# A change to a kernel

A Trainium2 kernel in raw Bass. Each change is traced through the code before it is run; then its result is given, and at the end why.

## The inputs

From the reference program:

~~~python
kernel_name = 'mk_macaron_d1_jaxref_r4_d8c627'
~~~

The reference program's inputs, by name, type and shape:

~~~text
L0_attn_resid: float32 [4, 1024, 512]
L0_attn_norm_w: float32 [512]
L0_attn_W_skip: float32 [512, 1024]
L0_attn_W_in: float32 [512, 1024]
L0_attn_conv_w: float32 [4, 1, 1024]
L0_attn_conv_b: float32 [1024]
L0_attn_W_delta_1: float32 [1024, 128]
L0_attn_W_delta_2: float32 [128, 1024]
L0_attn_b_delta_2: float32 [1024]
L0_attn_W_B: float32 [1024, 16]
L0_attn_W_C: float32 [1024, 16]
L0_attn_A_log: float32 [1024, 16]
L0_attn_W_D: float32 [1024]
L0_attn_W_out: float32 [1024, 512]
L0_ffn_W_up: float32 [2048, 512]
L0_ffn_W_gate: float32 [2048, 512]
L0_ffn_W_down: float32 [512, 2048]
~~~

## The kernel

This version passes the check below. Parts that the changes do not touch are left out, as marked.

~~~python
import numpy as np
import concourse.bass as bass
from concourse import mybir
from contextlib import ExitStack
P = 128
D, E, F, N, DD = 512, 1024, 2048, 16, 128
B, L = 4, 1024
TAPS = 4
TOK = B * L
CH = 256
TB = CH // P
NCH = TOK // CH
CPB = L // CH
DB, EB, FB = D // P, E // P, F // P
HE = EB // 2
DB_COLS = DD + 2 * N
STEPS = 2 * N
PAIRS = FB // 2
XSLOTS = 4
EPS = 1e-5
TEPS = 1e-8
QUARTERS = 4
XN_SCALE = 1024.0
# ... lines 24 to 34 left out
FILL_SLOTS = [
    ["T1_0", "T1_1"],
    ["U1_0", "G1_0"],
    ["U1_1", "G1_1"],
    ["U1_2", "G1_2"],
    ["U1_3", "G1_3"],
    ["U1_4", "G1_4"],
    ["U1_5", "G1_5"],
    ["U1_6", "G1_6"],
    ["U1_7", "G1_7"],
    [("DN1_0", 0, 16)],
    [("DN1_1", 0, 16)],
    [],
    ["Tp_0", "Tp_1"],
    [("IN_2", 0, 2)],
    [("IN_3", 0, 2)],
    [("IN_0", 0, 2)],
    [("IN_1", 0, 2)],
# ... lines 53 to 60 stand in the diff
    ["U1_0", "G1_0"],
    ["U1_1", "G1_1"],
    ["U1_2", "G1_2"],
    ["U1_3", "G1_3", "YT_2"],
# ... lines 65 to 67 left out
    [("DN1_0", 0, 3), ("OM_1", 0, 8)],
    ["U1_7", "G1_7"],
    [("DN1_1", 0, 1), ("DN1_0", 3, 9), ("DN1_1", 1, 2)],
    [("DN1_0", 9, 14)],
    ["T2_0", ("DN1_0", 14, 16), ("DN1_1", 2, 5)],
    [("DN1_1", 5, 12), ("SK_0", 0, 1), "T2_1"],
# ... lines 74 to 79 left out
    [("IN_3", 0, 2), ("IN_0", 0, 1), "U2_1"],
    ["YT_0", "YT_1", "G2_1", ("IN_0", 1, 2)],
# ... lines 82 to 85 left out
    ["DT", "D2_0", ("DN2_0", 8, 9)],
    ["D2_1", "U2_6"],
    ["G2_6", "D2_2", "U2_7", "D2_3", "G2_7"],
    [("DN2_0", 9, 11), ("DN2_1", 0, 11), ("DN2_0", 11, 15)],
    [("DN2_0", 15, 16), ("DN2_1", 11, 16)],
# ... lines 91 to 96 stand in the diff
    ["U1_2", "G1_2"],
    ["U1_3", "G1_3"],
    ["U1_4", "G1_4"],
# ... lines 100 to 120 stand in the diff
    ["D2_2", "D2_3"],
    [],
    [],
    [],
# ... lines 125 to 161 left out
PREV = {"YT_2", "YT_3", "OM_0", "OM_1", "T2_0", "T2_1", "DN2_0", "DN2_1"} | UG[2]
THIS = {"SK_0", "SK_1", "SK_2", "SK_3", "YT_0", "YT_1"}
NEXT = {"T1_0", "T1_1", "DN1_0", "DN1_1", "Tp_0", "Tp_1", "IN_0", "IN_1", "IN_2", "IN_3", "DB", "DT", "D2_0", "D2_1", "D2_2", "D2_3"} | UG[1]
PHASES = {"fill": NEXT, "first": THIS | NEXT, "loop": PREV | THIS | NEXT, "last": PREV | THIS, "drain": PREV}
PLAN = {"fill": FILL_SLOTS, "first": FIRST_SLOTS, "loop": LOOP_SLOTS, "last": LAST_SLOTS, "drain": LOOP_SLOTS}
# ... lines 167 to 179 left out
NBANK = 4
DELAY = 4
AHEAD, U_AHEAD = 2, 3
RING = 4
ACTS = 2
POOL_PAIRS = {1: [], 2: []}
# ... lines 186 to 191 stand in the diff
MASK_H = 0
SP_1 = 4
EDGE_STEPS, RSTD_STEPS, RMS_STEPS = 5, 5, 10
def turn(half):
# ... lines 196 to 198 left out
def step_of(ph, i, p):
    c, has = (i, THIS) if p >= DELAY else (i - 1, PREV)
    return (c, (p - DELAY) % STEPS) if has <= PHASES[ph] else None
BEFORE = [("T1_0", "U1_0"), ("T1_1", "U1_0"), ("T2_0", "U2_0"), ("T2_1", "U2_0"), ("G1_7", "T2_0"), ("G1_7", "T2_1"),
          ("G1_7", "DN1_0 end"), ("G1_7", "DN1_1 end"), ("DN1_0 end", "U2_0"), ("DN1_1 end", "U2_0"), ("OM_0 end", "SK_0"),
          ("OM_1 end", "SK_0"), ("OM_0 end", "OM_1 end"), ("SK_1 end", "YT_0"), ("SK_3 end", "Tp_0"), ("SK_3 end", "Tp_1"), ("Tp_0", "IN_2"),
# ... lines 205 to 217 left out
def after(ph, name, lag, s):
    return name in PHASES[ph] and s == USE_OF[ph][name] + lag
# ... lines 220 to 240 left out
JOBS = {(ph, p): [n for n in ORDER[ph] if BANK_OF[ph][n] == p] for ph in PHASES for p in range(NBANK)}
# ... lines 242 to 251 left out
def job_no(ph, i, name):
    p = BANK_OF[ph][name]
    size = {f: len(JOBS[f, p]) for f in PHASES}
    before = JOBS[ph, p].index(name)
    if ph != "fill":
        before += size["fill"]
    if ph == "loop":
        before = before + size["first"] - size["loop"] + size["loop"] * i
    elif ph in ("last", "drain"):
        before += size["first"] + size["loop"] * (NCH - 2) + (size["last"] if ph == "drain" else 0)
    return p, before
# ... lines 263 to 274 left out
    if ph in ("fill", "first"):
# ... lines 276 to 280 left out
    if ph in ("fill", "first"):
# ... lines 282 to 285 left out
def need(eng, sem, value):
    if isinstance(value, int) and value <= 0:
        return
    eng.wait_ge(sem, value)
def macaron_kernel(nc, resid, norm_w, W_skip, W_in, conv_w, conv_b, W_delta_1, W_delta_2, b_delta_2, W_B, W_C,
# ... lines 291 to 295 left out
    x_dram = resid.rearrange("b l d -> (b l) d").rearrange("(c t p) d -> c p t d", t=TB, p=P)
    out_dram = out.rearrange("b l d -> (b l) d").rearrange("(c t p) d -> c p t d", t=TB, p=P)
    ctx = ExitStack()
    with ctx:
# ... lines 300 to 311 left out
        NV = DB + TAPS * EB + 3 * EB
        vrow = sb("vrow", [NV, P])
# ... lines 314 to 319 left out
        ident = sb("ident", [P, P])
# ... lines 321 to 323 left out
        eps_c = sb("eps_c", [P, TB])
        mhalf_c = sb("mhalf_c", [P, TB])
        scale_c = sb("scale_c", [P, TB])
        minus_c = sb("minus_c", [P, TB])
# ... lines 328 to 334 left out
        xs = sb("xs", [P, XSLOTS, TB, D])
        carry = sb("carry", [P, 2, HE, N])
        a0 = sb("a0", [P, 2, HE, N])
# ... lines 338 to 356 left out
        tmp_h = tmp[:, :].rearrange("p (e t) -> p e t", e=HE)
        xr = tmp[:, :].rearrange("p (t d) -> p t d", t=TB)
        ln1 = sb("ln1", [P, HE, CH])
        relu1 = sb("relu1", [P, HE, CH])
        gates = relu1[:, :, :].rearrange("p (g e) t -> p g (e t)", g=GATES)
        xc = sb("xc", [P, EB, CH])
# ... lines 363 to 368 left out
        delta = sb("delta", [P, EB, CH])
# ... lines 370 to 378 left out
        x_loaded, out_stored = sem("x_loaded"), sem("out_stored")
        raw_loaded = [[sem(f"raw{m}_loaded{q}") for q in range(QUARTERS)] for m in range(3)]
        vec_loaded, alog_loaded = sem("vec_loaded"), sem("alog_loaded")
# ... lines 382 to 384 left out
        const_zero, const_ready, dve_const = sem("const_zero"), sem("const_ready"), sem("dve_const")
        abs_ready, asum_ready, asums_ready = sem("abs_ready"), sem("asum_ready"), sem("asums_ready")
        scale_step, gt_ready, q_ready = sem("scale_step"), sem("gt_ready"), sem("q_ready")
        qt_ready, q_saved = sem("qt_ready"), sem("q_saved")
        vec_ready, vcol_ready, vec_step = sem("vec_ready"), sem("vcol_ready"), sem("vec_step")
        a_exp, a_done = sem("a_exp"), sem("a_done")
        bank_ready = [sem(f"bank_ready{p}") for p in range(NBANK)]
        bank_used = [sem(f"bank_used{p}") for p in range(NBANK)]
        ub_step, ub_ready, abar_ready = sem("ub_step"), sem("ub_ready"), sem("abar_ready")
        a0_ready, masked, x0_ready = sem("a0_ready"), sem("masked"), sem("x0_ready")
# ... lines 395 to 399 left out
        ln_stats, ln_moments, xn_ready = sem("ln_stats"), sem("ln_moments"), sem("xn_ready")
        rstd_step, rms_step = sem("rstd_step"), sem("rms_step")
# ... lines 402 to 408 left out
        sp_step, delta_ready, u_ready = sem("sp_step"), sem("delta_ready"), sem("u_ready")
# ... lines 410 to 414 left out
        sums, vecs = bank[free[0]], bank[free[1]]
# ... lines 416 to 421 left out
        def phases(eng, run):
            run("fill", -1)
            run("first", 0)
# ... lines 425 to 428 left out
        def hidden_units(ph, s):
            return [(int(n[1]), int(n[3])) for n in ORDER[ph] if n[0] == "G" and after(ph, n, n in EARLY[ph], s)]
        @block.sync
        def _(sp):
            def load_raw(m, w):
                for q in range(QUARTERS):
# ... lines 435 to 440 stand in the diff
            sp.dma_start(vrow[o:o + TAPS * EB, :], conv_w.rearrange("k o (r p) -> (k o r) p", p=P)).then_inc(vec_loaded, 16)
            o += TAPS * EB
# ... lines 443 to 449 stand in the diff
            sp.dma_start(w_in[:, :, :], W_in.rearrange("(d p) e -> p d e", p=P)).then_inc(win_loaded, 16)
            sp.dma_start(w_db[:, :, 0:DD], W_delta_1.rearrange("(e p) r -> p e r", p=P)).then_inc(wdb_loaded, 16)
            sp.dma_start(w_db[:, :, DD:DD + N], W_B.rearrange("(e p) n -> p e n", p=P)).then_inc(wdb_loaded, 16)
            sp.dma_start(w_db[:, :, DD + N:], W_C.rearrange("(e p) n -> p e n", p=P)).then_inc(wdb_loaded, 16)
            sp.dma_start(w_d2[:, :], W_delta_2).then_inc(wd2_loaded, 16)
            sp.dma_start(w_skip[:, :, :], W_skip.rearrange("(d p) e -> p d e", p=P)).then_inc(wsk_loaded, 16)
            def load_w_out():
                sp.wait_ge(q_saved, ALL_SAVED)
                sp.dma_start(w_out[:, :, :], W_out.rearrange("(e p) d -> p e d", p=P)).then_inc(wout_loaded, 16)
            def load_x(c):
                sp.wait_ge(x_loaded, 16 * c)
                sp.dma_start(xs[:, bass.ds(c % XSLOTS, 1), :, :].rearrange("p s t d -> p (s t) d"),
                             x_dram[bass.ds(c, 1)].rearrange("s p t d -> p (s t) d")).then_inc(x_loaded, 16)
            def store(ph, i):
                for t in range(TB):
                    bk, before = job_no(ph, i, f"DN2_{t}")
                    sp.wait_ge(bank_used[bk], before + 1)
                    sp.sem_inc(sp_go, 1)
# ... lines 468 to 470 left out
                sp.wait_ge(out_stored, 16 * i)
                sp.sem_inc(sp_go, 1)
            def store_b(ph, i):
                c = i + 1
                bk, before = job_no(ph, i, "DT")
                sp.wait_ge(bank_used[bk], before + 1)
                sp.sem_inc(sp_go, 1)
                if not isinstance(c, int) or c:
                    sp.wait_ge(bb_loaded[1], 16 * planes_loaded(c - 1, LOADS - 1))
                    sp.sem_inc(sp_go, 1)
                sp.dma_start(b_dram, bT[:, :]).then_inc(b_stored, 16)
                sp.wait_ge(b_stored, 16 * (c + 1))
                sp.sem_inc(sp_go, 1)
            def load_planes(c, q):
                if not isinstance(c, int) or c or q >= 2:
                    last = max(s for s in range(STEPS) if planes_of(s) == (q - 2) % LOADS)
                    sp.wait_ge(ub_ready, STEPS * (c - (q < 2)) + last + 1)
                    sp.sem_inc(sp_go, 1)
# ... lines 489 to 491 left out
            def run(ph, i):
# ... lines 493 to 495 left out
                if ph in ("first", "loop"):
                    if ph == "first":
                        load_x(2)
                    else:
                        sp.wait_ge(x_loaded, 16 * i + 32)
                        sp.sem_inc(sp_go, 1)
                        with_next = i + 2
                        sp.dma_start(xs[:, bass.ds(with_next % XSLOTS, 1), :, :].rearrange("p s t d -> p (s t) d"),
                                     x_dram[bass.ds(with_next % NCH, 1)].rearrange("s p t d -> p (s t) d")
                                     ).then_inc(x_loaded, 16)
# ... lines 506 to 514 left out
            phases(sp, run)
            sp.wait_ge(out_stored, 16 * NCH)
        @block.gpsimd
        def _(pool):
            def go():
                pool.sem_inc(pool_go, 1)
            pl = nc.gpsimd
            pl.memset(ident[:, :], 0.0).then_inc(const_zero, 1)
            pl.memset(ident16[:, :], 0.0).then_inc(const_zero, 1)
            pl.memset(ones[:, :], 1.0)
            pl.memset(eps_c[:, :], EPS)
            pl.memset(mhalf_c[:, :], -0.5)
            pl.memset(scale_c[:, :], XN_SCALE)
            pl.memset(minus_c[:, :], -1.0)
            pool.wait_ge(const_zero, 2)
            pl.affine_select(out=ident[:, :], in_=ident[:, :], compare_op=ALU.not_equal, fill=1.0, base=0,
                             pattern=[[-1, P]], channel_multiplier=1).then_inc(const_ready, 1)
            pl.affine_select(out=ident16[:, :], in_=ident16[:, :], compare_op=ALU.not_equal, fill=1.0, base=0,
                             pattern=[[-1, P]], channel_multiplier=1).then_inc(const_ready, 1)
            def scan_columns():
                pool.wait_ge(a_exp, 1)
                pl.tensor_scalar(a_neg[:, :, :], a_neg[:, :, :], -1.0, None, ALU.mult).then_inc(a_done, 1)
                pool.wait_ge(dve_const, B + 3)
                pool.wait_ge(vec_step, 2)
            def u_times_b(i, s):
                S, half, n = STEPS * i + s, s // N, state_of(s)
                q = planes_of(s)
# ... lines 542 to 548 stand in the diff
                need(pool, hT_ready, 2 * used + 2)
                need(pool, carry_saved, used + 1)
                go()
                pl.tensor_tensor(h[:, s % RING, :, :], u[:, :, :],
                                 bb[:, planes_of(s) % 2, s % PLANES:s % PLANES + 1, :].broadcast_to([P, HE, CH]),
                                 ALU.mult).then_inc(ub_step, 1)
                need(pool, ub_step, S + 1)
                pl.tensor_tensor(h[:, s % RING, :, 0], h[:, s % RING, :, 0], a0[:, half, :, n], ALU.add).then_inc(ub_ready, 1)
            def first_state(c, half):
                need(pool, a0_ready, 2 * c + half + 1)
                need(pool, masked, 2 * c - 1 + half)
                go()
                pl.tensor_tensor(a0[:, half, :, :], a0[:, half, :, :], carry[:, half, :, :], ALU.mult).then_inc(x0_ready, 1)
            def rstd(ph, i, kind):
                r = RSTD_STEPS * rstd_run(ph, i, kind)
                need(pool, ln_moments, TB * ln_run(ph, i, kind) + TB)
                pl.tensor_tensor(rt[:, 0, :], mv[:, :, 1], eps_c[:, :], ALU.add).then_inc(rstd_step, 1)
                pl.tensor_tensor(rt[:, 6, :], mv[:, :, 0], minus_c[:, :], ALU.mult).then_inc(rstd_step, 1)
                need(pool, rstd_step, r + 2)
                pl.tensor_tensor(rt[:, 1, :], rt[:, 0, :], mhalf_c[:, :], ALU.pow).then_inc(rstd_step, 1)
                need(pool, rstd_step, r + 3)
                pl.tensor_tensor(rt[:, 2, :], rt[:, 1, :], scale_c[:, :], ALU.mult).then_inc(rstd_step, 1)
                need(pool, rstd_step, r + 4)
                pl.tensor_tensor(rt[:, 7, :], rt[:, 6, :], rt[:, 2, :], ALU.mult).then_inc(rstd_step, 1)
            def rms(ph, i):
                k = RMS_STEPS * (i + 1)
                need(pool, ln_moments, TB * ln_run(ph, i, "p") + TB)
                pl.tensor_tensor(rt[:, 0, :], mv[:, :, 1], eps_c[:, :], ALU.add).then_inc(rms_step, 1)
                pl.tensor_tensor(rt[:, 6, :], mv[:, :, 0], minus_c[:, :], ALU.mult).then_inc(rms_step, 1)
                need(pool, rms_step, k + 2)
                pl.tensor_tensor(rt[:, 1, :], rt[:, 0, :], mhalf_c[:, :], ALU.pow).then_inc(rms_step, 1)
                need(pool, rms_step, k + 3)
                pl.tensor_tensor(rt[:, 3, :], rt[:, 1, :], rt[:, 1, :], ALU.mult).then_inc(rms_step, 1)
                pl.tensor_tensor(rt[:, 7, :], rt[:, 6, :], rt[:, 1, :], ALU.mult).then_inc(rms_step, 1)
                need(pool, rms_step, k + 5)
                pl.tensor_tensor(rt[:, 4, :], rt[:, 3, :], mv[:, :, 1], ALU.mult).then_inc(rms_step, 1)
                need(pool, rms_step, k + 6)
                pl.tensor_tensor(rt[:, 3, :], rt[:, 4, :], eps_c[:, :], ALU.add).then_inc(rms_step, 1)
# ... lines 587 to 598 left out
            def softplus(c, half):
                need(pool, sp_step, 4 * (c + 1))
                dd = delta[:, half * HE:(half + 1) * HE, :]
# ... lines 602 to 618 left out
            def add_edges(ph, i, half):
                c = i + 1
                need(pool, edge_step, EDGE_STEPS * (c + 1))
                for q in (2 * half, 2 * half + 1):
                    bk, before = job_no(ph, i, f"IN_{q}")
# ... lines 624 to 630 left out
            def hidden_gate(ph, i, kind, p):
                g = gate_no(ph, i, kind, p)
                for name in (f"U{kind}_{p}", f"G{kind}_{p}"):
                    bk, before = job_no(ph, i, name)
                    need(pool, bank_used[bk], before + 1)
                pl.tensor_tensor(act[:, p % ACTS, :], act[:, p % ACTS, :], gates[:, g % GATES, :],
                                 ALU.mult).then_inc(hidden_gated, 1)
# ... lines 638 to 642 left out
            def u_of(c, half, S):
                need(pool, ub_ready, S)
                need(pool, delta_ready, 2 * c + half + 1)
                need(pool, xc_ready, 2 * c + turn(half) + 1)
                go()
                pl.tensor_tensor(u[:, :, :], delta[:, half * HE:(half + 1) * HE, :],
                                 xc[:, half * HE:(half + 1) * HE, :], ALU.mult).then_inc(u_ready, 1)
            def gated(ph, i, q):
                bk, before = job_no(ph, i, f"YT_{q}")
                need(pool, bank_used[bk], before + 1)
                gate = f"SK_{q}"
                if q < 2:
                    bk, before = job_no(ph, i, gate)
                else:
                    bk, before = job_no(phase_of(i - 1), i - 1, gate)
                need(pool, bank_used[bk], before + 1)
                qb = slice(2 * q, 2 * q + 2)
                pl.tensor_tensor(gz[:, qb, :], xw[:, qb, :], gz[:, qb, :], ALU.mult).then_inc(z_ready, 1)
            def x_times_d(i, half):
                need(pool, z_ready, 4 * i - 2 + 2 * half)
                need(pool, xc_ready, 2 * i + 2)
                go()
                hb = slice(half * HE, (half + 1) * HE)
                pl.tensor_tensor(xw[:, hb, :], xc[:, hb, :], wd[:, hb].unsqueeze(2).broadcast_to([P, HE, CH]),
                                 ALU.mult).then_inc(xw_ready, 1)
# ... lines 668 to 675 stand in the diff
                        u_times_b(*step)
                    if s == MASK_H and "IN_0" in has:
                        edges(i + 1)
                    for half in range(2):
                        if after(ph, f"IN_{2 * half + 1}", 0, s):
                            add_edges(ph, i, half)
                    if after(ph, "OM_1", 0, s):
                        rstd(ph, i, "2")
                    for q in range(QT):
                        if after(ph, f"YT_{q}", 0, s):
# ... lines 686 to 691 left out
                            hidden_gate(ph, i, kind, p)
                        else:
                            hidden_low(ph, i, kind, p)
                    if after(ph, "DN1_1", 0, s):
# ... lines 696 to 704 stand in the diff
                    if scan and s == SP_1 + 2:
                        first_state(i, 1)
# ... lines 707 to 716 stand in the diff
            ac = nc.scalar
            def ready(ph, i, name):
                bk, before = job_no(ph, i, name)
                need(sc, bank_ready[bk], before + 1)
                return bk, bank[bk]
            def x_high(ph, i, kind, k):
                bk, pp = ready(ph, i, f"T{kind}_{k}")
                ac.activation(xh[:, 2 * k:2 * k + 2, :].rearrange("p d t -> p (d t)"), pp, ACT.Copy).then_inc(xh_ready, 1)
            def normalise(ph, i, kind, slot):
                row = 2
                if kind == "p":
                    row = 1
                    need(sc, rms_step, RMS_STEPS * (i + 1) + 5)
                else:
                    need(sc, rstd_step, RSTD_STEPS * rstd_run(ph, i, kind) + 5)
                sc.sem_inc(act_go, 1)
                for t in range(TB):
                    ac.activation(xn[:, t, :], xs[:, slot, t, :], ACT.Identity, scale=rt[:, row, t:t + 1],
                                  bias=rt[:, 7, t:t + 1]).then_inc(xn_ready, 1)
            junk = q_down[:, :, :].rearrange("p f d -> p (f d)").bitcast(f32)
            def sum_abs(m, q):
                sc.wait_ge(raw_loaded[m][q], 16)
                if m or q:
                    sc.wait_ge(abs_ready, QUARTERS * m + q)
                ac.activation(junk, wraw[m][:, q * F:(q + 1) * F], ACT.Abs, accum_out=asum[:, m, q:q + 1]).then_inc(abs_ready, 1)
            def save_q(m, part):
                for b in range(QB):
                    sc.wait_ge(qt_ready, QB * (2 * m + part) + b + 1)
                    ac.activation(qT[m][:, b, part * (F // 2):(part + 1) * (F // 2)], q_banks[b].bitcast(f16), ACT.Copy,
                                  saturate=False).then_inc(q_saved, 1)
            def save_q_down(r):
                for b in range(2):
                    sc.wait_ge(qt_ready, UPGATE_SAVED + 2 * r + b + 1)
# ... lines 750 to 769 stand in the diff
            def exps(i, s):
                S, half, n = STEPS * i + s, s // N, state_of(s)
                if s % N == 0:
                    need(sc, delta_ready, 2 * i + half + 1)
                for r in range(2):
                    need(sc, scanned, 2 * S - 1 + r)
                    for e in range(2):
                        k = half * HE + 2 * r + e
                        ins = ac.activation(abar[r][:, e, 1:], delta[:, k, 1:], ACT.Exp, scale=a_neg[:, k, n:n + 1])
                    ins.then_inc(abar_ready, 1)
            def save_carry(i, s):
                need(sc, scanned, 2 * (STEPS * i + s + 1))
                ac.activation(carry[:, s // N, :, state_of(s)], h[:, s % RING, :, CH - 1], ACT.Copy).then_inc(carry_saved, 1)
            def first_decay(c, half):
# ... lines 784 to 787 left out
                ins.then_inc(a0_ready, 1)
            def tanh_up(ph, i, kind, p):
# ... lines 790 to 792 left out
                ac.activation(act[:, p % ACTS, :], pp, ACT.Tanh, scale=tanh_sc[:, 0:1]).then_inc(tanh_ready, 1)
            def gate_copy(ph, i, kind, p):
# ... lines 795 to 799 left out
                ac.activation(gates[:, g % GATES, :], pp, ACT.Copy, scale=HID_SCALE).then_inc(bank_used[bk], 1)
            def hidden_high(ph, i, kind, p):
                if p in POOL_PAIRS[kind]:
                    need(sc, hidden_gated, gate_no(ph, i, kind, p) + 1)
                else:
                    bk, before = job_no(ph, i, f"G{kind}_{p}")
# ... lines 806 to 808 left out
            def x_norm_T(ph, i, k):
                bk, pp = ready(ph, i, f"Tp_{k}")
                for d in range(2):
                    ins = ac.activation(xrT[:, 2 * k + d, :], pp[:, d * CH:(d + 1) * CH], ACT.Copy,
                                        scale=nw[:, 2 * k + d:2 * k + d + 1])
# ... lines 814 to 834 left out
            def conv_tanh(i, half):
# ... lines 836 to 840 left out
                ac.activation(tmp_h, xc[:, half * HE:(half + 1) * HE, :], ACT.Tanh).then_inc(ctanh_ready, 1)
            def delta_b_c(ph, i):
                need(sc, c_copied, i + 1)
                bk, pp = ready(ph, i, "DB")
                ac.activation(dbn[:, :, :], pp[:, 0:TB * DB_COLS].rearrange("p (t n) -> p t n", t=TB),
                              ACT.Copy).then_inc(bank_used[bk], 1)
            def softplus_in(ph, i, q):
                bk, pp = ready(ph, i, f"D2_{q}")
                pos, mag = (delta, tmp_h) if q < 2 else (relu1, ln1)
                if q == 2:
                    need(sc, hidden_gated, len(POOL_PAIRS[1]) * (i + 2) + len(POOL_PAIRS[2]) * max(i, 0))
                for e in range(2):
                    b, k = 2 * q + e, 2 * (q % 2) + e
# ... lines 854 to 859 stand in the diff
                    bk, before = job_no(ph, i, f"D2_{q}")
                    need(sc, bank_used[bk], before + 1)
                ac.activation(tmp_h, tmp_h, ACT.Exp, scale=-1.0).then_inc(sp_step, 1)
                ac.activation(ln1[:, :, :], ln1[:, :, :], ACT.Exp, scale=-1.0).then_inc(sp_step, 1)
                need(sc, sp_step, 4 * c + 2)
                ac.activation(tmp_h, tmp_h, ACT.Ln, bias=1.0).then_inc(sp_step, 1)
                ac.activation(ln1[:, :, :], ln1[:, :, :], ACT.Ln, bias=1.0).then_inc(sp_step, 1)
            def copy_c(i):
                for t in range(TB):
                    need(sc, y_added[t], STEPS * i)
                ac.activation(ccur[:, :, :], dbn[:, :, DD + N:], ACT.Copy).then_inc(c_copied, 1)
            def rms_scaled(ph, i, slot):
                need(sc, rms_step, RMS_STEPS * (i + 1) + 10)
                sc.sem_inc(act_go, 1)
                for t in range(TB):
                    ins = ac.activation(xr[:, t, :], xs[:, slot, t, :], ACT.Identity, scale=rt[:, 2, t:t + 1],
                                        bias=rt[:, 6, t:t + 1])
                ins.then_inc(xr_ready, 1)
            def delta_b_rows(ph, i):
# ... lines 879 to 881 left out
                ac.activation(bT[:, :], pp[0:N, CH:2 * CH], ACT.Copy).then_inc(bank_used[bk], 1)
            def skip_tanh(ph, i, q):
                bk, pp = ready(ph, i, f"SK_{q}")
                ac.activation(gz[:, 2 * q:2 * q + 2, :].rearrange("p e t -> p (e t)"), pp, ACT.Tanh,
                              scale=0.5).then_inc(gtanh_ready, 1)
            def run(ph, i):
                has = PHASES[ph]
# ... lines 889 to 911 left out
                nslot = (i + 1) % XSLOTS
                pslot = (i - 1) % XSLOTS
                for s in range(STEPS):
# ... lines 915 to 919 left out
                    if after(ph, "OM_1", 1, s):
                        if "Tp_0" in has:
                            need(sc, x12_ready, i + 1)
                        normalise(ph, i, "2", pslot)
                    if after(ph, "DN1_1", 1, s):
                        if "T2_0" in has:
# ... lines 926 to 934 stand in the diff
                        evacuate(name)
                    step = step_of(ph, i, s + 1)
                    if step:
                        save_carry(*step)
                    if scan and s == DELAY:
# ... lines 940 to 949 stand in the diff
                        if after(ph, f"IN_{2 * half + 1}", 1, s):
                            conv_tanh(i, half)
                    if ph == "fill" and s - 1 in DOWN_SLOT:
                        save_q_down(DOWN_SLOT.index(s - 1))
# ... lines 954 to 957 left out
        def _(ve):
            v = nc.vector
            def go():
                ve.sem_inc(dve_go, 1)
            v.memset(keep[:, :], -1).then_inc(dve_const, 1)
            ve.wait_ge(dve_const, 1)
            for b in range(B):
# ... lines 965 to 970 stand in the diff
                v.bn_stats(st[:, t, :], xs[:, slot, t, :]).then_inc(ln_stats, 1)
            def moments(ph, i, kind):
                need(ve, ln_stats, TB * ln_run(ph, i, kind) + TB)
                go()
                for t in range(TB):
                    v.bn_aggr(mv[:, t, :], st[:, t, :]).then_inc(ln_moments, 1)
            def ready(ph, i, name):
                bk, before = job_no(ph, i, name)
                need(ve, bank_ready[bk], before + 1)
                return bk, bank[bk]
            def x_low(ph, i, kind, k):
                need(ve, xh_ready, 2 * ffn_run(ph, i, kind) + k + 1)
                bk, pp = ready(ph, i, f"T{kind}_{k}")
                v.tensor_tensor(xl[:, 2 * k:2 * k + 2, :].rearrange("p d t -> p (d t)"), pp,
                                xh[:, 2 * k:2 * k + 2, :].rearrange("p d t -> p (d t)"), ALU.subtract).then_inc(bank_used[bk], 1)
            def scale(m):
                ve.wait_ge(abs_ready, QUARTERS * (m + 1))
                v.reduce_sum(asum1[:, m:m + 1], asum[:, m, :], AX.X).then_inc(asum_ready, 1)
                ve.wait_ge(asums_ready, m + 1)
                v.tensor_scalar(wscale[:, m:m + 1], sums[:, m:m + 1], 1.0 / (F * D), TEPS, ALU.mult,
                                ALU.add).then_inc(scale_step, 1)
                ve.wait_ge(scale_step, 3 * m + 1)
                v.tensor_scalar(thr[:, 0, m:m + 1], wscale[:, m:m + 1], 0.5, None, ALU.mult).then_inc(scale_step, 1)
                v.tensor_scalar(thr[:, 1, m:m + 1], wscale[:, m:m + 1], -0.5, None, ALU.mult).then_inc(scale_step, 1)
                ve.wait_ge(scale_step, 3 * m + 3)
            def ternary(m, piece, lo, cols):
                if piece >= 2:
                    ve.wait_ge(qt_ready, QB * (piece - 1) if piece <= 5 else UPGATE_SAVED + 2 * (piece - 5))
                src, dst = wraw[m][:, lo:lo + cols], qh[:, piece % 2, 0:cols]
                v.tensor_scalar(dst, src, thr[:, 0, m:m + 1], None, ALU.is_gt).then_inc(gt_ready, 1)
# ... lines 1001 to 1015 stand in the diff
            v.tensor_scalar(vcol[:, DB:DB + (TAPS + 1) * EB], vcol[:, DB:DB + (TAPS + 1) * EB], 0.5, None,
                            ALU.mult).then_inc(vec_step, 1)
            ternary(1, 3, HALF_COLS, HALF_COLS)
            x_low("fill", -1, 1, 0)
            x_low("fill", -1, 1, 1)
            scale(2)
            v.tensor_scalar(tanh_sc[:, :], wscale[:, 0:1], -0.5 / XN_SCALE, None, ALU.mult).then_inc(vec_step, 1)
            v.tensor_tensor(prod_sc[:, 0:1], wscale[:, 0:1], wscale[:, 1:2], ALU.mult).then_inc(scale_step, 1)
            ve.wait_ge(scale_step, 10)
            v.tensor_tensor(prod_sc[:, 1:2], prod_sc[:, 0:1], wscale[:, 2:3], ALU.mult).then_inc(scale_step, 1)
            ve.wait_ge(scale_step, 11)
            v.tensor_scalar(down_sc[:, :], prod_sc[:, 1:2], -0.5 * 0.5 / (HID_SCALE * XN_SCALE * XN_SCALE), None,
                            ALU.mult).then_inc(scale_step, 1)
            ve.wait_ge(scale_step, 12)
            def scan_of(i, s):
                S = STEPS * i + s
                need(ve, ub_ready, S + 1)
                for r in range(2):
                    need(ve, abar_ready, 2 * S + r + 1)
                    hr = h[:, s % RING, 2 * r:2 * r + 2, :].rearrange("p e t -> p (e t)")
                    v.tensor_tensor_scan(hr, abar[r].rearrange("p e t -> p (e t)"), hr, 0.0, ALU.mult, ALU.add).then_inc(scanned, 1)
            def mask_carry(c, half, saved):
                need(ve, carry_saved, saved)
                first = keep[:, c:c + 1] if isinstance(c, int) else keep[:, bass.ds(c, 1)]
                v.tensor_tensor(carry[:, half, :, :].bitcast(i32), carry[:, half, :, :].bitcast(i32),
                                first.unsqueeze(2).broadcast_to([P, HE, N]), ALU.bitwise_and).then_inc(masked, 1)
            def y_add(ph, i, s):
                S, half, n = STEPS * i + s, s // N, state_of(s)
                if s == 0:
                    need(ve, c_copied, i + 1)
                if s % N == 0 and (half == 1 or ph == "loop" or ph == "last"):
                    for q in (2 * (1 - half), 2 * (1 - half) + 1):
                        bk, before = job_no(ph, i, f"YT_{q}")
# ... lines 1049 to 1059 left out
            def hidden_up(ph, i, kind, p):
# ... lines 1061 to 1063 left out
                v.scalar_tensor_tensor(out=a, in0=a, scalar=1.0, in1=pp, op0=ALU.add, op1=ALU.mult).then_inc(bank_used[bk], 1)
            def hidden_gate(ph, i, kind, p):
                up, before = job_no(ph, i, f"U{kind}_{p}")
# ... lines 1067 to 1069 left out
                v.scalar_tensor_tensor(out=a, in0=pp, scalar=HID_SCALE, in1=a, op0=ALU.mult,
                                       op1=ALU.mult).then_inc(bank_used[bk], 1)
            def add_to_stream(ph, i, name, slot, factor):
                bk, pp = ready(ph, i, name)
                xx = xs[:, slot, int(name[-1]), :]
                v.scalar_tensor_tensor(out=xx, in0=pp, scalar=factor, in1=xx, op0=ALU.mult, op1=ALU.add).then_inc(bank_used[bk], 1)
                need(ve, bank_used[bk], job_no(ph, i, name)[1] + 1)
            def mask_history(c):
                need(ve, conv_begun, QT * c)
                first = keep[:, c:c + 1] if isinstance(c, int) else keep[:, bass.ds(c, 1)]
                v.tensor_tensor(hist[:, :, :].bitcast(i32), hist[:, :, :].bitcast(i32),
                                first.unsqueeze(2).broadcast_to([P, EB, TAPS - 1]), ALU.bitwise_and).then_inc(hist_masked, 1)
            def conv(ph, i, q):
# ... lines 1083 to 1086 left out
                for tap in range(begin, TAPS - 1):
                    far = TAPS - 1 - tap
                    for e in range(2):
                        b = 2 * q + e
                        if tap > begin:
                            need(ve, conv_step, g + 2 * (tap - 1 - begin) + e + 1)
                        ins = v.scalar_tensor_tensor(out=xc[:, b, far:], in0=pp[:, e * CH:(e + 1) * CH - far],
                                                     scalar=cw[:, tap * EB + b:tap * EB + b + 1], in1=xc[:, b, far:],
                                                     op0=ALU.mult, op1=ALU.add)
                        ins.then_inc(bank_used[bk] if (tap, e) == (TAPS - 2, 1) else conv_step, 1)
            def conv_silu(i, half):
                c = i + 1
# ... lines 1099 to 1104 stand in the diff
                gg = gz[:, 2 * q:2 * q + 2, :].rearrange("p e t -> p (e t)")
                v.scalar_tensor_tensor(out=gg, in0=gg, scalar=1.0, in1=pp, op0=ALU.add, op1=ALU.mult).then_inc(bank_used[bk], 1)
            def y_plus_x(ph, i, q):
                bk, pp = ready(ph, i, f"YT_{q}")
                qb = slice(2 * q, 2 * q + 2)
                need(ve, xw_ready, 2 * (i if q < 2 else i - 1) + q // 2 + 1)
                yx = xw[:, qb, :]
                ins = v.tensor_tensor(yx.rearrange("p e t -> p (e t)"), pp, yx.rearrange("p e t -> p (e t)"), ALU.add)
                ins.then_inc(bank_used[bk], 1)
            def run(ph, i):
                if ph == "first":
                    ve.wait_ge(q_saved, ALL_SAVED)
                    for r in range(2):
                        v.memset(abar[r][:, :, 0], 0.0).then_inc(abar_zero, 1)
                    ve.wait_ge(abar_zero, 2)
                for s in range(STEPS):
# ... lines 1121 to 1123 left out
                    if s == MASK_H and "IN_0" in PHASES[ph]:
# ... lines 1125 to 1127 left out
                    if s == MASK_0 and ph in ("first", "loop"):
                        mask_carry(i + 1, 0, STEPS * i + N)
                    for name in results(ph, s, late=False):
                        use(ph, i, name)
                    step = step_of(ph, i, s - 1)
# ... lines 1133 to 1138 stand in the diff
                    for name in results(ph, s, late=True):
                        use(ph, i, name)
            def use(ph, i, name):
                nslot = (i + 1) % XSLOTS
# ... lines 1143 to 1146 left out
                elif name[0] == "G":
                    if t not in POOL_PAIRS[int(name[1])]:
                        hidden_gate(ph, i, int(name[1]), t)
                elif name[:2] in ("T1", "T2"):
# ... lines 1151 to 1163 left out
                elif name[:2] == "SK":
                    skip_gate(ph, i, t)
                elif name[:2] == "YT":
                    y_plus_x(ph, i, t)
            def background(ph, i, s):
                has = PHASES[ph]
                nslot = (i + 1) % XSLOTS
                pslot = (i - 1) % XSLOTS
                for q in range(QT):
                    if after(ph, f"IN_{q}", 0, s):
                        conv(ph, i, q)
# ... lines 1175 to 1181 stand in the diff
                    moments(ph, i, "n")
            phases(ve, run)
        @block.tensor
        def _(pe):
            te = nc.tensor
            def sum_all(m):
                pe.wait_ge(asum_ready, m + 1)
                te.matmul(sums[:, m:m + 1], ones[:, :], asum1[:, m:m + 1], start=True, stop=True).then_inc(asums_ready, 1)
            def ternary_T(m, part):
                piece = 2 * m + part
                pe.wait_ge(q_ready, piece + 1)
# ... lines 1193 to 1199 left out
            def ternary_down_T(r):
                pe.wait_ge(q_ready, 4 + r + 1)
# ... lines 1202 to 1209 left out
            def states_T(i, s):
                S = STEPS * i + s
# ... lines 1212 to 1217 left out
            def opened(ph, i, name, lo=0):
                bk, before = job_no(ph, i, name)
# ... lines 1220 to 1222 left out
            def used(ph, i, name, by):
                bk, before = job_no(ph, i, name)
# ... lines 1225 to 1312 left out
            def job(ph, i, name, lo, hi):
# ... lines 1314 to 1328 left out
                elif name[:2] == "SK":
                    project(ph, i, name, w_skip, lo, hi)
                elif name == "DB":
                    delta_b_c(ph, i)
                elif name[:2] == "D2":
                    delta_2(ph, i, int(name[3]))
                elif name == "DT":
                    delta_b_T(ph, i)
                elif name[:2] == "YT":
                    y_T(ph, i, int(name[3]))
# ... lines 1339 to 1350 stand in the diff
            ternary_T(1, 1)
            sum_all(2)
            pe.wait_ge(q_saved, UPGATE_SAVED)
            pe.wait_ge(scale_step, 7)
            loaded_for = {"IN_2": (win_loaded, 1), "DB": (wdb_loaded, 3), "D2_0": (wd2_loaded, 1)}
            def run(ph, i):
                has = PHASES[ph]
                if ph == "first":
# ... lines 1359 to 1392 left out
~~~

## The check

Each version is built for the chip and then run in the instruction-level simulator with its race detector on. The run must end, and the outputs must be finite and agree with the reference within bounds. A version can fail by a data race, a semaphore race, a deadlock, NaN or inf, wrong values, a read of memory that it has not written, or a refusal by the build. The simulator fills memory that was never written with NaN and refuses most reads of bytes that still belong to an earlier tile.

## Change 1, to the kernel above

~~~diff
--- before.py
+++ after.py
@@ -53,8 +53,9 @@
     [],
     [],
     ["DB"],
-    ["DT", "D2_0", "D2_1"],
-    ["D2_2", "D2_3"], [], [], [], [], [], [], [], [], [], [],
+    ["DT"],
+    ["D2_0", "D2_1"],
+    ["D2_2", "D2_3"], [], [], [], [], [], [], [], [], [],
 ]
 LOOP_SLOTS = [
     ["T1_0", "T1_1", ("OM_0", 0, 4)],
@@ -91,6 +92,9 @@
     [],
 ]
 FIRST_SLOTS = [
+    [],
+    [],
+    [],
     ["T1_0", "T1_1"],
     ["U1_0", "G1_0"],
     ["U1_1", "G1_1"],
@@ -100,21 +104,18 @@
     ["U1_5", "G1_5"],
     ["U1_6", "G1_6"],
     ["U1_7", "G1_7"],
-    [("SK_0", 0, 2)],
     [("DN1_0", 0, 10)],
     [("DN1_0", 10, 16), ("DN1_1", 0, 4)],
     [("DN1_1", 4, 16)],
+    [("SK_0", 0, 2)],
     [("SK_1", 0, 2)],
     [("SK_2", 0, 2)],
     [("SK_3", 0, 2)],
     ["Tp_0", "Tp_1"],
     [("IN_2", 0, 2)],
-    [("IN_3", 0, 2)],
-    [],
-    [],
-    ["YT_0", "YT_1", ("IN_0", 0, 2)],
+    ["YT_0", "YT_1", ("IN_3", 0, 2)],
+    [("IN_0", 0, 2)],
     [("IN_1", 0, 2)],
-    [],
     [],
     ["DB"],
     ["DT", "D2_0", "D2_1"],
@@ -186,6 +187,7 @@
 GATES = 2
 XD_0 = 2
 XD_1 = 8
+NEXT_LN_FILL = 17
 NEXT_LN = 29
 MASK_1 = 8
 MASK_0 = 24
@@ -435,6 +437,7 @@
                     sp.dma_start(wraw[m][:, q * F:(q + 1) * F].rearrange("p (f d) -> p f d", d=w.shape[1]),
                                  w[q * F * P // w.shape[1]:(q + 1) * F * P // w.shape[1], :].rearrange("(f p) d -> p f d", p=P)
                                  ).then_inc(raw_loaded[m][q], 16)
+            sp.dma_start(xs[:, 0, :, :], x_dram[0]).then_inc(x_loaded, 16)
             load_raw(0, W_up)
             sp.dma_start(vrow[0:DB, :], norm_w.rearrange("(r p) -> r p", p=P)).then_inc(vec_loaded, 16)
             o = DB
@@ -443,7 +446,6 @@
             for v in (conv_b, b_delta_2, W_D):
                 sp.dma_start(vrow[o:o + EB, :], v.rearrange("(r p) -> r p", p=P)).then_inc(vec_loaded, 16)
                 o += EB
-            sp.dma_start(xs[:, 0, :, :], x_dram[0]).then_inc(x_loaded, 16)
             load_raw(1, W_gate)
             load_raw(2, W_down)
             sp.dma_start(a_neg[:, :, :], A_log.rearrange("(e p) n -> p e n", p=P)).then_inc(alog_loaded, 16)
@@ -542,7 +544,8 @@
                 if s == 0 or q > planes_of(s - 1):
                     need(pool, bb_loaded[q % 2], 16 * planes_loaded(i, q))
                 if s % N == 0:
-                    u_of(i, half, S)
+                    if S:
+                        u_of(i, half, S)
                     need(pool, u_ready, 2 * i + half + 1)
                     need(pool, x0_ready, 2 * i + half + 1)
                 used = S - RING
@@ -668,8 +671,7 @@
             def run(ph, i):
                 has = PHASES[ph]
                 scan = "SK_0" in has
-                if ph == "first":
-                    scan_columns()
+                next_ln = NEXT_LN_FILL if ph == "fill" else NEXT_LN
                 for s in range(STEPS):
                     step = step_of(ph, i, s + U_AHEAD)
                     if step:
@@ -696,9 +698,9 @@
                         rms(ph, i)
                     if after(ph, "DN1_1", 1, s):
                         x12(ph, i)
-                    if after(ph, "D2_3", 2, s):
+                    if ph != "fill" and after(ph, "D2_3", 2, s):
                         softplus(i + 1, 0)
-                    if after(ph, "D2_3", 3, s):
+                    if ph != "fill" and after(ph, "D2_3", 3, s):
                         first_state(i + 1, 0)
                     if scan and s == SP_1:
                         softplus(i, 1)
@@ -707,10 +709,11 @@
                     for half in range(2):
                         if s == (XD_0, XD_1)[half] and scan:
                             x_times_d(i, half)
-                    if s == NEXT_LN and "T1_0" in has:
+                    if s == next_ln and "T1_0" in has:
                         rstd(ph, i, "n")
             rstd("fill", -1, "1")
             pool.wait_ge(q_saved, UPGATE_SAVED)
+            scan_columns()
             phases(pool, run)
         @block.scalar
         def _(sc):
@@ -750,20 +753,22 @@
                     ac.activation(q_down[:, 8 * b:8 * b + 8, r * P:(r + 1) * P],
                                   q_banks[b].bitcast(f16).rearrange("p (f d) -> p f d", f=8), ACT.Copy,
                                   saturate=False).then_inc(q_saved, 1)
-            for q in range(QUARTERS):
-                sum_abs(0, q)
-            for q in range(QUARTERS):
-                sum_abs(1, q)
+            for m in range(2):
+                for q in range(QUARTERS):
+                    sum_abs(m, q)
             save_q(0, 0)
+            sc.wait_ge(q_ready, 2)
+            normalise("fill", -1, "1", 0)
             save_q(0, 1)
-            for q in range(QUARTERS):
-                sum_abs(2, q)
+            x_high("fill", -1, 1, 0)
+            x_high("fill", -1, 1, 1)
+            sum_abs(2, 0)
+            sum_abs(2, 1)
+            save_q(1, 0)
+            sum_abs(2, 2)
+            sum_abs(2, 3)
             sc.wait_ge(alog_loaded, 16)
             ac.activation(a_neg[:, :, :], a_neg[:, :, :], ACT.Exp).then_inc(a_exp, 1)
-            normalise("fill", -1, "1", 0)
-            x_high("fill", -1, 1, 0)
-            x_high("fill", -1, 1, 1)
-            save_q(1, 0)
             save_q(1, 1)
             sc.wait_ge(vec_step, 2)
             sc.wait_ge(q_saved, UPGATE_SAVED)
@@ -854,6 +859,14 @@
                     ac.activation(pos[:, k, :], pp[:, e * CH:(e + 1) * CH], ACT.Relu, bias=b2[:, b:b + 1])
                     ins = ac.activation(mag[:, k, :], pp[:, e * CH:(e + 1) * CH], ACT.Abs, bias=b2[:, b:b + 1])
                 ins.then_inc(bank_used[bk], 1)
+            def softplus_log_half(half):
+                mag = tmp_h if half == 0 else ln1[:, :, :]
+                for q in (2 * half, 2 * half + 1):
+                    bk, before = job_no("fill", -1, f"D2_{q}")
+                    need(sc, bank_used[bk], before + 1)
+                ac.activation(mag, mag, ACT.Exp, scale=-1.0).then_inc(sp_step, 1)
+                need(sc, sp_step, 2 * half + 1)
+                ac.activation(mag, mag, ACT.Ln, bias=1.0).then_inc(sp_step, 1)
             def softplus_log(ph, i):
                 c = i + 1
                 for q in range(QT):
@@ -926,9 +939,12 @@
                             for k in range(2):
                                 bk, before = job_no(ph, i, f"T2_{k}")
                                 need(sc, bank_ready[bk], before + 1)
+                        if ph == "fill":
+                            rms_scaled(ph, i, nslot)
                         normalise(ph, i, "p", nslot)
-                        rms_scaled(ph, i, nslot)
-                    if "T1_0" in has and s == NEXT_LN + 1:
+                        if ph != "fill":
+                            rms_scaled(ph, i, nslot)
+                    if "T1_0" in has and s == (NEXT_LN_FILL if ph == "fill" else NEXT_LN) + 1:
                         need(sc, x12_ready, i + 2)
                         normalise(ph, i, "n", (i + 2) % XSLOTS)
                     for name in results(ph, s, late=True):
@@ -940,10 +956,15 @@
                         copy_c(i)
                     for kind, p in hidden_units(ph, s):
                         hidden_high(ph, i, kind, p)
-                    if after(ph, "D2_3", 1, s):
+                    if ph == "fill":
+                        if after(ph, "D2_1", 0, s):
+                            softplus_log_half(0)
+                    elif after(ph, "D2_3", 1, s):
                         softplus_log(ph, i)
-                    if after(ph, "D2_3", 2, s):
+                    elif after(ph, "D2_3", 2, s):
                         first_decay(i + 1, 0)
+                    if ph == "first" and s == 2:
+                        softplus_log_half(1)
                     if scan and s == SP_1 + 1:
                         first_decay(i, 1)
                     for half in range(2):
@@ -965,6 +986,8 @@
                 v.memset(keep[:, b * CPB:b * CPB + 1], 0).then_inc(dve_const, 1)
             v.memset(carry[:, :], 0.0).then_inc(dve_const, 1)
             v.memset(hist[:, :, :], 0.0).then_inc(dve_const, 1)
+            v.memset(a0[:, 0, 0:2, :], 0.0).then_inc(a0_ready, 1)
+            v.memset(a0[:, 0, 2:HE, :], 0.0).then_inc(x0_ready, 1)
             ve.wait_ge(dve_const, B + 3)
             def stats(ph, i, kind, slot, t):
                 go()
@@ -1001,15 +1024,15 @@
                 ve.wait_ge(gt_ready, piece + 1)
                 v.scalar_tensor_tensor(out=dst, in0=src, scalar=thr[:, 1, m:m + 1], in1=dst, op0=ALU.is_lt,
                                        op1=ALU.subtract).then_inc(q_ready, 1)
+            ve.wait_ge(x_loaded, 16)
+            for t in range(TB):
+                stats("fill", -1, "1", 0, t)
+            moments("fill", -1, "1")
             scale(0)
             for part in range(2):
                 ternary(0, part, part * HALF_COLS, HALF_COLS)
             scale(1)
             ternary(1, 2, 0, HALF_COLS)
-            ve.wait_ge(x_loaded, 16)
-            for t in range(TB):
-                stats("fill", -1, "1", 0, t)
-            moments("fill", -1, "1")
             ve.wait_ge(vec_ready, 1)
             v.tensor_copy(vcol[:, :], vecs[:, 0:NV]).then_inc(vcol_ready, 1)
             ve.wait_ge(vcol_ready, 1)
@@ -1099,6 +1122,12 @@
                 need(ve, ctanh_ready, 2 * c + turn(half) + 1)
                 xx = xc[:, half * HE:(half + 1) * HE, :]
                 v.scalar_tensor_tensor(out=xx, in0=tmp_h, scalar=1.0, in1=xx, op0=ALU.add, op1=ALU.mult).then_inc(xc_ready, 1)
+            def first_u():
+                ve.wait_ge(sp_step, 2)
+                dd = delta[:, 0:HE, :]
+                v.tensor_tensor(dd, dd, tmp_h, ALU.add).then_inc(delta_ready, 1)
+                ve.wait_ge(delta_ready, 1)
+                v.tensor_tensor(u[:, :, :], dd, xc[:, 0:HE, :], ALU.mult).then_inc(u_ready, 1)
             def skip_gate(ph, i, q):
                 need(ve, gtanh_ready, QT * i + q + 1)
                 bk, pp = ready(ph, i, f"SK_{q}")
@@ -1133,6 +1162,8 @@
                     if step:
                         y_add(ph, *step)
                     background(ph, i, s)
+                    if ph == "fill" and after(ph, "D2_1", 0, s):
+                        first_u()
                     if ph == "fill" and s in DOWN_SLOT:
                         r = DOWN_SLOT.index(s)
                         ternary(2, 4 + r, r * F, F)
@@ -1175,7 +1206,7 @@
                 for half in range(2):
                     if after(ph, f"IN_{2 * half + 1}", 1, s):
                         conv_silu(i, half)
-                if "T1_0" in has and s == NEXT_LN:
+                if "T1_0" in has and s == (NEXT_LN_FILL if ph == "fill" else NEXT_LN):
                     need(ve, x_loaded, 16 * (i + 3))
                     for t in range(TB):
                         stats(ph, i, "n", (i + 2) % XSLOTS, t)
@@ -1339,12 +1370,12 @@
                 else:
                     out_proj(ph, i, name, lo, hi)
             pe.wait_ge(const_ready, 2)
+            pe.wait_ge(vec_loaded, 16 * 5)
+            te.transpose(vecs[:, 0:NV], vrow[:, :], ident[0:NV, 0:NV]).then_inc(vec_ready, 1)
             sum_all(0)
             ternary_T(0, 0)
             sum_all(1)
             ternary_T(0, 1)
-            pe.wait_ge(vec_loaded, 16 * 5)
-            te.transpose(vecs[:, 0:NV], vrow[:, :], ident[0:NV, 0:NV]).then_inc(vec_ready, 1)
             job("fill", -1, "T1_0", 0, 1)
             job("fill", -1, "T1_1", 0, 1)
             ternary_T(1, 0)
~~~

### Trace

1. The hunks in order.
 - FILL: DT, D2_0/1 and D2_2/3 take slots 20, 21 and 22.
 - FIRST: three empty slots lead; SK_0, IN_3, YT and IN_0 move.
 - `NEXT_LN_FILL = 17`: the next chunk's statistics come earlier in fill, on Pool, Scalar and Vector.
 - Sync: x chunk 0 is loaded first.
 - Pool: `u_of` is skipped when S is 0, `scan_columns()` moves before the phases, and softplus/first_state are dropped in fill.
 - Scalar: prelude reordered (`xn`, `xh`, `junk`); new `softplus_log_half` on `tmp_h`, `ln1`, `sp_step`; rms_scaled and normalise "p" swap in fill; first_decay dropped in fill.
 - Vector: `a0` memsets on `a0_ready`/`x0_ready`, statistics moved up, new `first_u` on `delta`, `u`.
 - PE: the vrow transpose moves up.

2. Do the slot lists keep 32 entries? FILL: D2_2/3 is slot 22 with 9 empties, so 23 + 9 = 32. FIRST drops six entries (SK_0, IN_3, two empties, the YT line, one empty) and gains six (three empties, SK_0, the YT/IN_3 line, IN_0). DB stays at slot 25. In FIRST, DN1 covers 12–14, SK_0..3 15–18, Tp 19, IN_2 20, YT 21, IN_0 22, IN_1 23. `("SK_1 end", "YT_0")` and `("SK_3 end", "Tp_0")` hold. y_add uses step s-5, so step 15 falls at s=20, before YT at 21. Job numbers are derived from the lists; the bank assignment lines are left out.

3. Can the prelude lock up?
 - Scalar takes abs 0 and 1 (abs_ready 8), then save_q(0,0), then `sc.wait_ge(q_ready, 2)`.
 - Vector reaches q_ready 2 with pieces 0 and 1, which have no `qt_ready` wait, after scale(0) (abs_ready 4, asums_ready 1).
 - PE's transpose needs only DMAs and const_ready, then sum_all(0).
 - normalise needs rstd_step 5, fed by the moments Vector now does first, after x_loaded 16.
 - PE: ternary_T(0,1), T1 after xn, ternary_T(1,0) on q_ready 3. Piece 2 waits qt_ready QB, piece 3 waits 2·QB.
 - Vector's x_low needs xh_ready, which Scalar gives before sum_abs(2,·). scale(2) needs abs_ready 12; sum_abs(2,2) and (2,3) follow save_q(1,0), whose q_ready 3 does not need scale(2).
 - save_q(1,1) needs q_ready 4, which Vector reaches before x_low. No cycle appears.

4. Does the earlier transpose clobber `vecs`? `sums` and `vecs` are different banks. The older order already let ternary_T(1,0) run between the transpose and the vcol copy, on q_ready 3, so `q_banks` cannot contain that bank without a conflict there. `vec_ready` still guards the copy.

5. `scan_columns()` now runs after UPGATE_SAVED. a_exp precedes save_q(1,1) on Scalar, and vec_step 2 comes from Vector's prelude, which needs nothing of Pool's phases. It finishes sooner than before. The old fill had Pool's first_state(0,0) waiting on first_decay(0,0) before scan_columns existed on the queue, so first_decay(0,0) could not have carried an `a_done` wait that is now lost.

6. Counts of `sp_step`. Half 0 in fill: Exp gives 1, wait 1, Ln gives 2. Half 1 in "first" s=2: Exp gives 3, wait 2·1+1 = 3, Ln gives 4. Pool's softplus(0,1) at s=4 waits 4. Chunk 1's softplus_log waits 4·1+2 = 6. These agree. first_u waits 2; half 1's Exp is behind the Ln on Scalar, whose queue the Trainium skill calls strict FIFO, so that wait cannot be met without the Ln.

7. Is softplus_log_half(0) placed after D2_1's evacuation? It sits after the late `evacuate(name)` of the same s and waits bank_used for D2_0 and D2_1. Relu into `delta` precedes the Abs that carries each increment. first_u then reads `delta` and `tmp_h` behind sp_step 2. Its `xc` half 0 was written by Vector itself; DB's matmul consumes xc, and D2 follows DB, so sp_step 2 lies behind it. `delta_ready` 1 is waited before u reads the sum.

8. Can `delta_ready` or `u_ready` be met by a wrong increment? Pool reaches softplus(0,1) at s=4, after u_times_b(0,0) at s=1, since (1+3)-4 = 0. That waits u_ready 1, which follows Vector's delta_ready. u_of(0,1) comes at s=17. Ordered.

9. `tmp_h` is next overwritten by rms_scaled's `xr` in first, slot 15 or so. Scalar's exps(0,0) waits delta_ready 1 before that, and that increment is the add that read tmp_h.

10. `a0`: chunk 0's carry is zero, so zeros are the right product. Memsets give a0_ready 1 and x0_ready 1. first_state(0,1) waits a0_ready 2·0+1+1 = 2, which needs both the memset and first_decay(0,1). Pool's own x0 increment follows its wait at 1. u_times_b at s=16 waits 2. Both memsets lie far ahead of Vector's u_ready increment, which Pool also waits on.

11. `if S:` in the loop, where i may be a register value: a raising truth test would break the build. softplus_in already evaluates `max(i, 0)` in loop phases, which takes a truth value of a comparison on the same kind of object. True is the wanted branch there. Nothing printed makes it raise.

12. NEXT_LN_FILL. Vector at 17 waits x_loaded 32, chunk 1; its load in fill stands in left-out lines. Pool's rstd rewrites rt and moments rewrites mv while earlier readers may remain: rms_scaled → Tp → IN → conv on Vector (IN slots 13–16) → ln_moments orders xr's reads. normalise "n" at 18 waits x12_ready 1; x12 runs at about slot 12. ln runs stay in the order 1, p, n.

13. The swap in fill: rms_scaled waits rms_step 10, which covers 5. x12 reads xn and its waits are left out; if it waited on xr_ready alone, the swap would expose xn. The printed lines do not show that, and no guess is made. The `xn_ready` count keeps its order.

14. The elif chain in Scalar: lags 1 and 2 of D2_3 fall on different s, so softplus_log and first_decay both still run outside fill.

15. Weighed: no printed line yields a fault. The riskiest new access is Vector's write of `u` and `delta` in first_u, closed by `ve.wait_ge(sp_step, 2)` before it and `need(pool, u_ready, 2 * i + half + 1)` after it. The remaining doubt is x12's unseen waits. The forecast is a pass.

Verdict before the run: it passes the check (chance of passing: 77 in 100).

### Result

The version failed with a data race.

~~~text
RaceCondition: Single-core race (core 0)
READ(eps_c) without proper synchronization with prior op WRITE(eps_c) which is Pool instruction #8, but this READ is only synchronized with Pool instructions through #6.
Prior Instruction I-1021 :  PL Memset out=[dt.float32@eps_c_set:[[2, 128], [1, 2]]] mode=Const constant=925353388 
Current Instruction I-1033 :  PL TensorTensor wait:S[ln_moments]>=2 out=[dt.float32@rt_set:[[16, 128], [1, 2]]] in=[dt.float32@mv_set+1:[[4, 128], [2, 2]], dt.float32@eps_c_set:[[2, 128], [1, 2]]] op=AluOpType.add  update:S[rstd_step]++1
~~~

## Trying a fix

The message names `eps_c`: its Pool memset (I-1021, Pool #8) and the first add of `rstd("fill", -1, "1")` (I-1033), which waits for `ln_moments` 2 and is ordered only behind Pool #6. The memsets of `ones`, `eps_c`, `mhalf_c`, `scale_c` and `minus_c` raise no semaphore, and `const_zero` 2 covers only the two before them, so #6 is likely `ident16`'s. Before, `moments` stood behind `scale(0)`: `asums_ready` came from PE, which had waited for `const_ready` 2, and those increments follow all memsets on Pool. The change puts Vector's first statistics and `moments` ahead of `scale(0)`, so `ln_moments` rests on x alone and that order is gone. `rstd` must itself be ordered behind the memsets. A Pool wait for `const_ready` 2 before it covers all four constants and keeps the early statistics.

~~~diff
--- before.py
+++ after.py
@@ -712,4 +712,5 @@
                     if s == next_ln and "T1_0" in has:
                         rstd(ph, i, "n")
+            pool.wait_ge(const_ready, 2)
             rstd("fill", -1, "1")
             pool.wait_ge(q_saved, UPGATE_SAVED)
~~~

Both `const_ready` increments sit on the affine selects, after every constant memset in Pool's queue, so the wait orders `eps_c`, `mhalf_c`, `minus_c` and `scale_c` before their reads. The selects need only `const_zero` 2, so no cycle arises, and no count changes. The remaining risk is a second race that this early stop hid: the waits of `x12` after the swap in fill, `a_neg`, or the new `tmp_h` and `delta` accesses, some of them behind left-out lines. Chance of passing: 77 in 100.

The patched version passed the check.

The run confirms that the `const_ready` wait cures the reported race, and no second fault showed; the patched version was not run on a chip. It also waits for both affine selects, whose outputs `rstd` does not read. Increments on the four memsets with a larger `const_zero` wait would be another place. "`ln_moments` rests on x alone" is false: Vector's `ve.wait_ge(dve_const, B + 3)` also stands before it.

## Why change 1 failed

The deciding rule, from the message, is that for the check Pool queue order alone does not order a write and a later read; an increment on the write itself or on a later Pool compute instruction has to be waited for, or an explicit drain has to stand between them. Before the change, the chain through `scale(0)` supplied that for all four constants.

On a chip, memset and read both start at partition 0 over 128 partitions, so each core reads what it wrote. The skill's GPSIMD page warns only of partitions a different core wrote; checker only, likely (not run).

The trace in hindsight. Step 3 fell short; its statements are true. It says normalise is "fed by the moments Vector now does first" and tests the move only for a cycle. It never asked what order the moved block had inherited from `scale(0)`, or whether the early `ln_moments` still ordered everything `rstd` reads. No step visited `eps_c`, `minus_c`, `mhalf_c` or `scale_c`. The printed memsets without increments, the `const_zero` wait at 2 and the `rstd` operands would have shown the gap.

Step 13 left the swap in fill open over unseen `x12` waits; the run found no race there. The slot counts in step 2, the waits in step 3 and the `sp_step` values in step 6 recount correctly. Step 15's "no printed line yields a fault" is wrong, because the printed Pool lines hold this one, and its forecast of a pass falls with it.

To carry over. When a block that raises a semaphore moves ahead of other waits on its engine, list the orders its increment used to carry transitively, and check each consumer's operands, including constants written earlier on the consumer's own Pool queue without an increment.
